# A change to a kernel

A Trainium2 kernel in raw Bass. Each change is traced through the code before it is run; then its result is given, and at the end why.

## The inputs

From the reference program:

~~~python
kernel_name = 'mk_xattn_ffn_d2_seqx_r4_0d2c97'
~~~

The reference program's inputs, by name, type and shape:

~~~text
x: float32 [4, 512, 256]
ctx_768: float32 [4, 1601, 192]
mask_BxS_bf1: bool [4, 512]
mask_BxS2_bf1: bool [4, 1601]
L0_xattn_Wq: float32 [256, 256]
L0_xattn_bq: float32 [256]
L0_xattn_Wk: float32 [192, 256]
L0_xattn_bk: float32 [256]
L0_xattn_Wv: float32 [192, 256]
L0_xattn_bv: float32 [256]
L0_xattn_Wo: float32 [256, 256]
L0_xattn_bo: float32 [256]
L0_ffn_Wg: float32 [256, 8]
L0_ffn_W11: float32 [8, 256, 512]
L0_ffn_W12: float32 [8, 256, 512]
L0_ffn_W2: float32 [8, 512, 256]
L1_xattn_Wq: float32 [256, 128]
L1_xattn_Wk: float32 [192, 128]
L1_xattn_Wv: float32 [192, 256]
L1_xattn_W_film_in: float32 [256, 512]
L1_xattn_b_film_in: float32 [512]
L1_xattn_W_film_out: float32 [256, 512]
L1_xattn_b_film_out: float32 [512]
L1_xattn_g_norm_in: float32 [256]
L1_xattn_b_norm_in: float32 [256]
L1_xattn_g_norm_out: float32 [256]
L1_xattn_b_norm_out: float32 [256]
L1_xattn_g_ffn: float32 [256]
L1_xattn_b_ffn: float32 [256]
L1_xattn_W1: float32 [256, 1024]
L1_xattn_b1: float32 [1024]
L1_xattn_W2: float32 [1024, 256]
L1_xattn_b2: float32 [256]
L1_xattn_log_dt: float32 [256]
L1_xattn_A_re: float32 [256, 64]
L1_xattn_A_im: float32 [256, 64]
L1_xattn_C_re: float32 [256, 64]
L1_xattn_C_im: float32 [256, 64]
L1_xattn_D_skip: float32 [256]
L1_xattn_mod_gate: float32 []
L1_ffn_Wq: float32 [16, 64, 256]
L1_ffn_Wk: float32 [16, 64, 256]
L1_ffn_Wv: float32 [8, 64, 256]
L1_ffn_Ws: float32 [16, 8, 256]
L1_ffn_Wd: float32 [16, 8, 256]
L1_ffn_Wo: float32 [8, 256, 64]
~~~

## The kernel

This version passes the check below. Parts that the changes do not touch are left out, as marked.

~~~python
from contextlib import ExitStack
import numpy as np
import concourse.bass as bass
from concourse import mybir
F32 = mybir.dt.float32
BF16 = mybir.dt.bfloat16
U8 = mybir.dt.uint8
I32 = mybir.dt.int32
ALU = mybir.AluOpType
ACT = mybir.ActivationFunctionType
AX = mybir.AxisListType
P = 128
NBATCH, SEQ, DIM = 4, 512, 256
QUARTER = 32
TILES = SEQ // P
DCH = DIM // P
GKEYS, DCTX = 1601, 192
CTXCH = 2
KCH = (GKEYS + P - 1) // P
KW = [min(P, GKEYS - P * k) for k in range(KCH)]
COLS = [(c, min(512, GKEYS - c)) for c in range(0, GKEYS, 512)]
# ... lines 22 to 28 stand in the diff
NEXP, INNER = 8, 512
ICH = INNER // P
H1, D1, TOPK = 4, 32, 32
ALL_DECIDED = int(np.float32(P * TOPK).view(np.int32))
DROPPED = -3.4e38
PART = 60
PARTS = [(c, min(PART, GKEYS - c)) for c in range(0, GKEYS, PART)]
MASKED = 3.0e38
NSTATE = 64
LB, LA = 32, 16
FCH = 2 * SEQ // P
HID = 4 * DIM
HCH = HID // P
H2, D2, E2 = 16, 64, 8
TWO_ONES = float(np.array(0x3F803F80, np.uint32).view(np.float32))
MAGIC = 12582912.0
TWO_PI = 6.283185307179586
LN_EPS = 1e-5
REGION = NBATCH * SEQ
BLOCKS = (2 * NBATCH * SEQ + NEXP * (P - 1)) // P
SLOTS = NEXP * REGION + BLOCKS * P
WORDS = 3 * DIM * INNER // P
BLOCK_COLS = [(c, min(13, BLOCKS - c)) for c in range(0, BLOCKS, 13)]
CTX0_AT = 25088
CTX_AT = 26880
AFTER_CTX = CTX_AT + 2 * GKEYS + 2
ARENA = 34600
ALL = 41092
QUAD = 4
def program(nc, a, dbg=None):
    ctx = ExitStack()
    with ctx:
        def sb(name, shape, dt=F32):
            return ctx.enter_context(nc.sbuf_tensor("sb_" + name, shape, dt))
        per_batch = {}
        def sem(name, increments):
            s = ctx.enter_context(nc.semaphore(name))
            per_batch[s.num] = increments
            return s
        def nth(b, s, n):
            return per_batch[s.num] * b + n
        xall = sb("xall", [P, NBATCH, TILES, DIM])
        xtn = sb("xtn", [P, 2 * TILES, DIM])
        xt, xn = xtn[:, 0:TILES, :], xtn[:, TILES:2 * TILES, :]
        xnT = sb("xnT", [P, DCH, SEQ])
        wv0 = sb("wv0", [P, CTXCH, DIM])
        wo0 = sb("wo0", [P, DCH, DIM])
        bv0 = sb("bv0", [P, DIM])
        bo0 = sb("bo0", [P, DIM])
        bq0 = sb("bq0", [P, DCH])
        bk0 = sb("bk0", [P, DCH])
        wg = sb("wg", [P, DCH, NEXP])
        b1 = sb("b1", [P, HCH])
        mod_gate = sb("mod_gate", [P, 1])
        k_cos = sb("k_cos", [P, FCH // 2, DIM])
        k_sin = sb("k_sin", [P, FCH // 2, DIM])
        k_cos0 = sb("k_cos0", [P, DIM])
        ident = sb("ident", [P, P])
        fold = sb("fold", [P, V0W])
        max_rows = sb("max_rows", [P, P], BF16)
        prio = sb("prio", [P, NEXP])
        phase = sb("phase", [P, 4])
        eps = sb("eps", [P, 1])
        quarter = sb("quarter", [P, 1])
        ln_stats = sb("ln_stats", [P, TILES, 6])
        ln_mv = sb("ln_mv", [P, TILES, 2])
        ln_std = sb("ln_std", [P, TILES])
        ln_rstd = sb("ln_rstd", [P, TILES])
        tmask = sb("tmask", [P, NBATCH * TILES])
        tmask8 = sb("tmask8", [P, NBATCH * TILES], U8)
        before = sb("before", [P, P], BF16)
        every = sb("every", [P, P], BF16)
        slot_base = sb("slot_base", [P, NEXP])
        slot0 = sb("slot0", [P, NEXP])
        iota = sb("iota", [P, BLOCKS])
        taken = sb("taken", [P, NBATCH * TILES, 2, 2])
        slots = sb("slots", [P, NBATCH * TILES, 2], I32)
        slot_f = sb("slot_f", [P, NBATCH * TILES, 2])
        y_slots = sb("y_slots", [P, NBATCH * TILES, 2], I32)
        rows_of = sb("rows_of", [P, BLOCKS], I32)
# ... lines 109 to 140 left out
        ps = ctx.enter_context(nc.psum_tensor("ps", [P, 8, 512], F32))
# ... lines 142 to 340 left out
        v_step = once("v_step")
# ... lines 342 to 355 left out
        s0_ready = sem("s0_ready", 64)
# ... lines 357 to 380 left out
        counted = sem("counted", 1)
        slots_ready = sem("slots_ready", 1)
# ... lines 383 to 456 left out
        def _(sp):
# ... lines 458 to 518 left out
            def stacks(b, g):
                hs = slice(4 * g, 4 * g + 4)
                rows = slice(4 * g * D0, (4 * g + 4) * D0)
                for i, part in enumerate(SPLIT_K):
                    sp.dma_start(k_stack[i * D0:(i + 1) * D0, hs, :],
                                 k_spill[b, part, rows].rearrange("(h d) k -> d h k", d=D0)).then_inc(stacked[g], 16)
                for i, part in enumerate(SPLIT_Q):
                    sp.dma_start(q_stack[i * D0:(i + 1) * D0, hs, :],
                                 q_spill[b, part, rows].rearrange("(h d) k -> d h k", d=D0)).then_inc(stacked[g], 16)
# ... lines 528 to 620 left out
        def _(pool):
# ... lines 622 to 641 left out
            for i, v in enumerate(v0s):
# ... lines 643 to 645 left out
                G.memset(vpad[:, 0:KCH - 1, :, D0 + 1:V0W], 0.0).then_inc(v0_pads, 1)
                G.memset(vpad[:, 0:KCH - 1, :, D0:D0 + 1], 1.0).then_inc(v0_pads, 1)
                pool.wait_ge(v0_pads, 5 * i + 3)
                G.memset(vpad[0:KW[-1], KCH - 1, :, D0 + 1:V0W], 0.0).then_inc(v0_pads, 1)
                G.memset(vpad[0:KW[-1], KCH - 1, :, D0:D0 + 1], 1.0).then_inc(v0_pads, 1)
# ... lines 651 to 653 left out
            for b in range(NBATCH):
                pool.wait_ge(slots_ready, nth(b, slots_ready, 1))
# ... lines 656 to 682 left out
            def link(ins):
                steps[0] += 1
                ins.then_inc(p_step, 1)
                pool.wait_ge(p_step, steps[0])
# ... lines 687 to 741 left out
        def _(act):
# ... lines 743 to 768 left out
            with act.Fori(0, NBATCH) as b:
# ... lines 770 to 777 left out
                for g in range(DCH):
                    A(q_f[:, g, :], ps[:, 6 + g, :], ACT.Identity, bias=bq0[:, g:g + 1], scale=D0 ** -0.5)
                    ins = A(q_p[:, 0, g, :], ps[:, 6 + g, :], ACT.Identity, bias=bq0[:, g:g + 1], scale=D0 ** -0.5)
# ... lines 781 to 984 left out
        def _(pe):
# ... lines 986 to 1045 left out
            def values(b, k, bank, col, ahead):
                if k == 0:
                    pe.wait_ge(ctx0_loaded, nth(b, ctx0_loaded, 16))
                    if b >= 2:
                        pe.wait_ge(slots_ready, nth(b - 2, slots_ready, 1))
# ... lines 1051 to 1100 left out
            def attend_bounded(b):
                NCK = H0 * KCH
                def pair(m):
# ... lines 1104 to 1106 left out
                    if m % 2 == 0 and k == 0:
                        pe.wait_ge(stacked[q], nth(b, stacked[q], 32 * NSPLIT // D0))
# ... lines 1109 to 1147 left out
                            tail_project(b - 1, 1)
                        if g == 15:
                            tail_turn(b - 1, xs, 0, 2)
                        if g == 17:
                            tail_turn(b - 1, xs, 1, 3)
                        if g == 19:
                            tail_gate(b - 1)
                        if g == 23:
                            tail_count(b - 1)
                    if b + 1 < NBATCH and g >= 28 and (g - 28) % 3 == 0:
                        k = 2 * ((g - 28) // 3)
                        for i in range(k, min(k + 2, KCH)):
                            values(b + 1, i, 7, DIM * (i % 2), 2)
                turn_quad(H0 // QUAD - 1)
            def attend_general(b):
                for g in range(4):
                    pe.wait_ge(stacked[g], nth(b, stacked[g], 32 * NSPLIT // D0))
                for n in range(H0 * TILES):
                    h, t = n // TILES, n % TILES
                    if n >= 2:
                        pe.wait_ge(s0_read, nth(b, s0_read, n - 1))
                    for j, (c0, w) in enumerate(COLS):
                        ins = mm(ps[:, 4 * (n % 2) + j, 0:w], q_stack[0:NSPLIT, h, t * P:(t + 1) * P],
                                 k_stack[0:NSPLIT, h, c0:c0 + w], start=True, stop=True)
                    ins.then_inc(s0_ready, 1)
                pe.wait_ge(nmax_ready, nth(b, nmax_ready, 1))
                for t in range(TILES):
                    ins = tr(ps[0:H0, 0, t * P:(t + 1) * P], neg_max[:, t, :], ident[:, :])
                ins.then_inc(nmaxT_done, 1)
                pe.wait_ge(nmax_stacked, nth(b, nmax_stacked, 48))
                pe.wait_ge(pads_ready, nth(b, pads_ready, 3))
                def value_product(n):
                    h, k = n // KCH, n % KCH
                    j = k % 4
                    pe.wait_ge(p0_ready, nth(b, p0_ready, n + 1))
                    if k == 0 and h >= 2:
                        pe.wait_ge(o0_ready, nth(b, o0_ready, h - 1))
                    mm(ps[32 * j:32 * j + 32, 4 + h % 2, :], v0s[b % 2][0:KW[k], k, h * V0W:(h + 1) * V0W], probs0[0:KW[k], n % 4, :],
                       start=(k < 4), stop=(k >= KCH - 4)).then_inc(pv0_done, 1)
                def turn_head(h):
                    pe.wait_ge(o0_ready, nth(b, o0_ready, h + 1))
                    if h >= 4:
                        pe.wait_ge(attn0_ready, nth(b, attn0_ready, h // QUAD))
                    for t in range(TILES):
                        ins = mm(ps[:, 7, (h % 4) * P + t * V0W:(h % 4) * P + (t + 1) * V0W], o_part[:, h % 2, t * P:(t + 1) * P],
                                 fold[:, :], start=True, stop=True)
                    ins.then_inc(o0_turned, 1)
                LAG = 3
                NCK = H0 * KCH
                for n in range(NCK + LAG):
                    if n < NCK:
                        h, k = n // KCH, n % KCH
                        if k == 0:
                            if h >= 1:
                                pe.wait_ge(low_ready, nth(b, low_ready, h))
                            mm(ps[:, 6, :], max_rows[:, :], q_stack[:, h, :], start=True, stop=True).then_inc(low_done, 1)
                        if n >= 4:
                            pe.wait_ge(t0_clipped, nth(b, t0_clipped, n - 3))
                        mm(ps[0:KW[k], n % 4, :], k_stack[:, h, k * P:k * P + KW[k]], q_stack[:, h, :],
                           start=True, stop=True).then_inc(t0_ready, 1)
                        if h >= 1 and k == 7:
                            turn_head(h - 1)
                    if n >= LAG:
                        value_product(n - LAG)
                turn_head(H0 - 1)
            n_xT = [0]
            def turn(b, src, ready, first):
                for t in range(TILES):
                    if ready is not None:
                        pe.wait_ge(ready, nth(b, ready, first + t + 1))
                    for c in range(DCH):
                        ins = tr(ps[:, 4 + c, t * P:(t + 1) * P], src[:, t, c * P:(c + 1) * P], ident[:, :])
                        if t == TILES - 1:
                            ins.then_inc(xT_done, 1)
                n_xT[0] += DCH
            close_input(pe)
            for k in range(KCH):
                values(0, k, k % 4, 0, 4)
            for b in range(NBATCH):
                pe.wait_ge(v0_ready, nth(b, v0_ready, KCH))
# ... lines 1228 to 1233 stand in the diff
                        for k in range(KCH):
                            values(b + 1, k, k % 4, 0, 4)
                with pe.Else():
                    attend_bounded(b)
            tail(NBATCH - 1)
            def block_turn(i):
                pe.wait_ge(gathered[i % 4], 16 * (i // 4 + 1))
                if i >= 2:
                    pe.wait_ge(xb_ready, i - 1)
                for c in range(DCH):
                    ins = tr(ps[:, i % 2, c * P:(c + 1) * P], xb[:, i % 4, c * P:(c + 1) * P], ident[:, :])
                ins.then_inc(xb_turned, 1)
            def fused_turn(i):
                pe.wait_ge(fused_ready, i + 1)
                if i >= 1:
                    pe.wait_ge(fusedT_ready, i)
                for j in range(ICH):
                    ins = tr(ps[:, 6, j * P:(j + 1) * P], fused[:, i % 2, j * P:(j + 1) * P], ident[:, :])
                ins.then_inc(fused_turned, 1)
            def block_down(i, w_at):
                pe.wait_ge(fusedT_ready, i + 1)
                if i >= 1:
                    pe.wait_ge(y_ready, i)
                for j in range(ICH):
                    ins = mm(ps[:, 7, 0:DIM], fusedT[:, i % 2, j, :], w_exp[:, bass.ds(w_at + (2 * DCH * INNER + j * DIM), DIM)],
                             start=(j == 0), stop=(j == ICH - 1))
                ins.then_inc(down_done, 1)
            pe.wait_ge(w_loaded, 16 * 3 * NEXP)
            pe.wait_ge(blocks_ready, 1)
            block_turn(0)
            for i in range(BLOCKS):
                w_at = pe.value_load(weights_of[0:1, i:i + 1], min_val=0, max_val=(NEXP - 1) * WORDS)
                pe.wait_ge(xb_ready, i + 1)
                if i >= 2:
                    pe.wait_ge(fused_ready, i - 1)
                for c in range(DCH):
                    ins = mm(ps[:, 2 + 2 * (i % 2), :], xbT[:, i % 2, c, :], w_exp[:, bass.ds(w_at + c * INNER, INNER)],
                             start=(c == 0), stop=(c == DCH - 1))
                ins.then_inc(gate_done, 1)
                if i >= 1:
                    fused_turn(i - 1)
                for c in range(DCH):
                    ins = mm(ps[:, 3 + 2 * (i % 2), :], xbT[:, i % 2, c, :], w_exp[:, bass.ds(w_at + (DCH + c) * INNER, INNER)],
                             start=(c == 0), stop=(c == DCH - 1))
                ins.then_inc(value_done, 1)
                if i + 1 < BLOCKS:
                    block_turn(i + 1)
                if i >= 1:
                    block_down(i - 1, w_before)
                w_before = w_at
            fused_turn(BLOCKS - 1)
            block_down(BLOCKS - 1, w_before)
            close_batch(pe, 1)
            for b in range(NBATCH):
                def context_item(n):
                    if n >= 2:
                        pe.wait_ge(c_ready, nth(b, c_ready, n - 1))
                    for c in range(CTXCH):
                        if n < len(COLS):
                            c0, w = COLS[n]
                            ins = mm(ps[:, 6 + n % 2, 0:w], wk1[:, c, :], ctxT[:, c, c0:c0 + w], start=(c == 0), stop=(c == CTXCH - 1))
                        else:
                            k = n - len(COLS)
                            ins = mm(ps[0:KW[k], 6 + n % 2, 0:DIM], ctxT[:, c, k * P:k * P + KW[k]], wv1[:, c, :],
                                     start=(c == 0), stop=(c == CTXCH - 1))
                    ins.then_inc(c_done, 1)
                pe.wait_ge(ctx_loaded, nth(b, ctx_loaded, 16))
                pe.wait_ge(late_loaded, 16 * 15)
                for n in range(len(COLS)):
                    context_item(n)
                turn(b, xt, xn_ready, 0)
                pe.wait_ge(xT_ready, n_xT[0])
                pe.wait_ge(c_ready, nth(b, c_ready, len(COLS)))
                for c in range(DCH):
                    ins = mm(ps[:, 6, :], wq1[:, c, :], xnT[:, c, :], start=(c == 0), stop=(c == DCH - 1))
                ins.then_inc(q1_done, 1)
                pe.wait_ge(q1_ready, nth(b, q1_ready, H1))
                def scores(n):
                    if n >= 1:
                        pe.wait_ge(s1_ready, nth(b, s1_ready, n))
# ... lines 1314 to 1480 left out
        def _(dve):
# ... lines 1482 to 1484 left out
            def setup_program():
# ... lines 1486 to 1488 left out
                def link(ins):
                    own[0] += 1
                    ins.then_inc(chain, 1)
                    dve.wait_ge(chain, own[0])
# ... lines 1493 to 1545 left out
                link(V.reciprocal(den, den))
# ... lines 1547 to 1572 left out
                link(V.tensor_scalar(bq0[:, :], bq0[:, :], D0 ** -0.5, None, ALU.mult))
                done(7)
                dve.wait_ge(setup_p, 1)
                blocks = ps[:, :, :].rearrange("p k (g d a) -> p (k g) d a", d=4, a=LA)
                for d in range(4):
                    for j in range(4):
                        ins = V.tensor_copy(k_time[LB * j:LB * (j + 1), :, d::4].rearrange("p c g -> p g c"),
                                            blocks[LB * d:LB * (d + 1), :, d, j::4])
                link(ins)
                done(8)
                dve.wait_ge(setup_p, 2)
                half = FCH // 2
                spec_k = ps[:, 2:6, :].rearrange("p b (j d) -> p (b j) d", d=DIM)
                link(V.tensor_copy(k_cos[:, :, :], spec_k[:, 0:half, :]))
                link(V.tensor_copy(k_sin[:, :, :], spec_k[:, half:FCH, :]))
                link(V.tensor_copy(k_cos0[:, :], k_cos[:, 0, :]))
                link(V.tensor_copy(k_cos0[0:1, :], k_sin[0:1, 0, :]))
                link(V.memset(k_sin[0:1, 0, :], 0.0))
                dve.drain().then_inc(setup_done, 1)
            setup_program()
            IN_STEPS = 5
            def in_tokens(n):
                dve.wait_ge(in_x, 16 * n)
                dve.wait_ge(in_xT_done, DCH * (n - 1) + 1)
                for t in range(TILES):
                    V.bn_stats(ln_stats[:, t, :], xt[:, t, :])
                dve.drain()
                for t in range(TILES):
                    V.bn_aggr(ln_mv[:, t, :], ln_stats[:, t, :]).then_inc(in_var, 1)
                dve.wait_ge(in_dev, n)
                V.reciprocal(ln_rstd[:, :], ln_std[:, :])
                dve.drain()
                for t in range(TILES):
                    V.tensor_scalar(xn[:, t, :], xt[:, t, :], ln_mv[:, t, 0:1], ln_rstd[:, t:t + 1], ALU.subtract, ALU.mult).then_inc(in_xn, 1)
            def prepare(b):
                steps = [0]
                def link(ins):
                    steps[0] += 1
                    ins.then_inc(in_step, 1)
                    dve.wait_ge(in_step, IN_STEPS * b + steps[0])
                dve.wait_ge(in_spilled_k, 48 * b + 1)
                dve.wait_ge(in_spilled_q, 48 * b + 1)
                dve.wait_ge(in_q_read, b + 1)
                link(V.tensor_tensor(q_r, q_f, q_p[:, 0], ALU.subtract))
                link(V.tensor_copy(q_p[:, 1], q_r))
                V.tensor_tensor(q_p[:, 2], q_r, q_p[:, 1], ALU.subtract).then_inc(in_q_parts, 1)
                for g in range(DCH):
                    dve.wait_ge(in_k_read, DCH * b + g + 1)
                    V.tensor_tensor(k_r[:, g, :], k_f[:, g, :], k_p[:, 0, g, 0:GKEYS], ALU.subtract).then_inc(in_k_rest, 1)
                    if g == 0:
                        in_tokens(b + 2)
                    dve.wait_ge(in_k_mid, DCH * b + g + 1)
                    V.tensor_tensor(k_p[:, 2, g, 0:GKEYS], k_r[:, g, :], k_p[:, 1, g, 0:GKEYS], ALU.subtract).then_inc(in_k_parts, 1)
                dve.wait_ge(in_norms_done, 2 * b + 1 + 1)
                V.tensor_reduce(norms[:, 0:1], ps[:, 6, :], AX.X, ALU.max).then_inc(in_norms_read, 1)
                dve.wait_ge(in_norms_done, 2 * b + 2 + 1)
                full = QUARTER * (len(COLS) - 1)
                V.tensor_reduce(norms[0:full, 1:2], ps[0:full, 7, :], AX.X, ALU.max)
                V.tensor_reduce(norms[full:P, 1:2], ps[full:P, 7, 0:COLS[-1][1]], AX.X, ALU.max).then_inc(in_norms_read, 1)
                dve.wait_ge(in_norms_read, 2 * b + 2 + 1)
                link(V.tensor_tensor(norms[:, 2:3], norms[:, 0:1], norms[:, 1:2], ALU.mult))
                link(V.tensor_scalar(norms[:, 3:4], norms[:, 2:3], BOUND * BOUND, None, ALU.is_le))
                link(V.tensor_tensor(bounded[:, :], bounded[:, :], norms[:, 3:4], ALU.mult))
                assert steps[0] == IN_STEPS
            V.memset(k_p[:, :, :, GKEYS:KPAD], 0.0)
            dve.sem_inc(in_xn, 1)
            dve.sem_inc(in_k_parts, 1)
            dve.sem_inc(in_norms_read, 1)
            in_tokens(1)
            with dve.Fori(0, NBATCH) as b:
                prepare(b)
            dve.drain().then_inc(bounds_ready, 1)
            dve.wait_ge(bounds_done, 1)
            V.tensor_scalar(general[0:1, 0:1], ps[0:1, 7, 0:1], P - 0.5, None, ALU.is_lt)
            dve.drain().then_inc(path_known, 1)
            dve.wait_ge(path_known, 1)
            use_general = dve.value_load(general[0:1, 0:1], min_val=0, max_val=1)
            def per(v, n):
                return v.unsqueeze(2).to_broadcast([P, v.shape[1], n])
            def head_rows(b, h, out, turned, link):
# ... lines 1653 to 1658 stand in the diff
            steps = [0]
            n_ln = [0, 0]
            def link(ins):
                steps[0] += 1
                ins.then_inc(v_step, 1)
                dve.wait_ge(v_step, steps[0])
            def layernorm(dst, src, ready):
                n_ln[0] += TILES
                n_ln[1] += 1
                for t in range(TILES):
                    link(V.bn_stats(ln_stats[:, t, :], src[:, t, :]))
                for t in range(TILES):
                    V.bn_aggr(ln_mv[:, t, :], ln_stats[:, t, :]).then_inc(ln_var, 1)
                dve.wait_ge(ln_dev, n_ln[1])
                link(V.reciprocal(ln_rstd[:, :], ln_std[:, :]))
                for t in range(TILES):
                    ins = V.tensor_scalar(dst[:, t, :], src[:, t, :], ln_mv[:, t, 0:1], ln_rstd[:, t:t + 1], ALU.subtract, ALU.mult)
                    ins.then_inc(ready, 1)
            def normalise(dst, src, t):
                link(V.bn_stats(ln_stats[:, t, :], src[:, t, :]))
                V.bn_aggr(ln_mv[:, t, :], ln_stats[:, t, :]).then_inc(ln_var, 1)
                n_ln[0] += 1
                n_ln[1] += 1
                dve.wait_ge(ln_dev, n_ln[1])
                link(V.reciprocal(ln_rstd[:, t:t + 1], ln_std[:, t:t + 1]))
                return V.tensor_scalar(dst[:, t, :], src[:, t, :], ln_mv[:, t, 0:1], ln_rstd[:, t:t + 1], ALU.subtract, ALU.mult)
            def affine(dst, src, t, gain, tmp, offset):
                link(V.bn_stats(ln_stats[:, t, :], src[:, t, :]))
                V.bn_aggr(ln_mv[:, t, :], ln_stats[:, t, :]).then_inc(ln_var, 1)
                n_ln[0] += 1
                n_ln[1] += 1
                dve.wait_ge(ln_var, n_ln[0])
                V.scalar_tensor_tensor(tmp, src[:, t, :], ln_mv[:, t, 0:1], gain, ALU.subtract, ALU.mult)
                dve.wait_ge(ln_dev, n_ln[1])
                link(V.reciprocal(ln_rstd[:, t:t + 1], ln_std[:, t:t + 1]))
                return V.scalar_tensor_tensor(dst, tmp, ln_rstd[:, t:t + 1], offset, ALU.mult, ALU.add)
            def rows(v):
                return v.unsqueeze(1).to_broadcast([P, TILES, DIM])
            def top2(vals, m, oh1, oh2, tmp):
                n = vals.shape[1]
                first = prio[:, :].unsqueeze(1).to_broadcast([P, n, NEXP])
                for k, oh in enumerate((oh1, oh2)):
                    src = vals if k == 0 else tmp
                    link(V.tensor_reduce(m, src, AX.X, ALU.max))
                    link(V.tensor_tensor(oh, src, per(m, NEXP), ALU.is_equal))
                    link(V.tensor_tensor(oh, oh, first, ALU.mult))
                    link(V.tensor_reduce(m, oh, AX.X, ALU.max))
                    link(V.tensor_tensor(oh, oh, per(m, NEXP), ALU.is_equal))
                    if k == 0:
                        link(V.scalar_tensor_tensor(tmp, oh, DROPPED, vals, ALU.mult, ALU.add))
            def values_in(b, k, bank, col, upto):
                dve.wait_ge(v0_done, nth(b, v0_done, upto))
                w = KW[k]
                V.tensor_tensor(v0s[b % 2][0:w, k, :].rearrange("p (h w) -> p h w", w=V0W)[:, :, 0:D0],
                                ps[0:w, bank, col:col + DIM].rearrange("p (h d) -> p h d", d=D0),
                                bv0[0:w, :].rearrange("p (h d) -> p h d", d=D0), ALU.add).then_inc(v0_ready, 1)
            def tail_evict(b, n):
                dve.wait_ge(tail_turned, nth(b, tail_turned, n + 1))
                V.tensor_copy(xnT[:, n % 2, :], ps[:, 7, :]).then_inc(tail_read, 1)
            def tail_add(b):
                for t in range(TILES):
                    dve.wait_ge(y0_done, nth(b, y0_done, t - t % 2 + 2))
                    link(V.tensor_tensor(xall[:, b, t, :], xall[:, b, t, :], ps[:, 7, (t % 2) * DIM:(t % 2 + 1) * DIM], ALU.add))
                    V.tensor_tensor(xall[:, b, t, :], xall[:, b, t, :], bo0[:, :], ALU.add).then_inc(x1_ready, 1)
            def tail_norm(b):
                if b:
                    dve.wait_ge(xs_spilled, nth(b - 1, xs_spilled, 16))
                dve.wait_ge(x1_ready, nth(b, x1_ready, TILES))
                layernorm(xs, xall[:, b], xs_ready)
            def tail_pick(b):
                dve.wait_ge(gl_done, nth(b, gl_done, 1))
                link(V.tensor_copy(gl, ps[:, 7, 0:TILES * NEXP].rearrange("p (t e) -> p t e", e=NEXP)))
                link(V.tensor_reduce(g_red[0], gl, AX.X, ALU.max))
                V.tensor_tensor(g_tmp[4], gl, per(g_red[0], NEXP), ALU.subtract).then_inc(gl_ready, 1)
                top2(gl, g_red[1], g_tmp[0], g_tmp[1], g_tmp[2])
                V.tensor_tensor(picks, g_tmp[0], g_tmp[1], ALU.add).then_inc(picked, 1)
                dve.wait_ge(g_exp, nth(b, g_exp, 1))
                link(V.tensor_reduce(g_red[2], g_tmp[5], AX.X, ALU.add))
                link(V.reciprocal(g_red[2], g_red[2]))
                link(V.tensor_tensor(g_tmp[5], g_tmp[5], per(g_red[2], NEXP), ALU.mult))
# ... lines 1739 to 1742 left out
                link(V.reciprocal(g_red[3], g_red[3]))
# ... lines 1744 to 1755 left out
                dve.drain().then_inc(slots_ready, 1)
# ... lines 1757 to 1761 left out
            def attend_bounded(b):
# ... lines 1763 to 1767 left out
                def quad_rows(q):
# ... lines 1769 to 1771 left out
                    V.reciprocal(r, o5[:, :, D0]).then_inc(head_step, 1)
                    dve.wait_ge(head_step, nth(b, head_step, q + 1))
                    V.tensor_tensor(attn0[:, :, QUAD * D0 * q:QUAD * D0 * (q + 1)].rearrange("p t (h d) -> p t h d", d=D0),
                                    ps[:, 6, :].rearrange("p (t h d) -> p t h d", t=TILES, d=V0W)[:, :, :, 0:D0],
                                    r.rearrange("p (t h) -> p t h", t=TILES).unsqueeze(3).to_broadcast([P, TILES, QUAD, D0]),
# ... lines 1777 to 1805 left out
                def link(ins):
                    steps[0] += 1
                    ins.then_inc(general_step, 1)
                    dve.wait_ge(general_step, nth(b, general_step, steps[0]))
# ... lines 1810 to 1917 left out
            for b in range(NBATCH):
# ... lines 1919 to 1944 left out
                def weight(n):
                    st = stat1[:, n % 3]
                    dve.wait_ge(sum1_ready, nth(b, sum1_ready, n + 1))
                    link(V.reciprocal(st[:, WEIGHT:WEIGHT + 1], st[:, SUM:SUM + 1]))
# ... lines 1949 to 2061 left out
                def head_sum(h):
                    dve.wait_ge(p2_ready, nth(b, p2_ready, TILES * (h + 1)))
                    link(V.reciprocal(rs2[:, :, h], sums2[:, :, h]))
# ... lines 2065 to 2104 left out
def layout(inp):
# ... lines 2106 to 2113 left out
    head_sum_w[np.arange(DIM), np.arange(DIM) // D0] = 1.0
# ... lines 2115 to 2124 left out
    before = (np.arange(P)[:, None] < np.arange(P)[None, :]).astype(np.uint16) * np.uint16(0x3F80)
# ... lines 2126 to 2168 left out
~~~

## The check

Each version is built for the chip and then run in the instruction-level simulator with its race detector on. The run must end, and the outputs must be finite and agree with the reference within bounds. A version can fail by a data race, a semaphore race, a deadlock, NaN or inf, wrong values, a read of memory that it has not written, or a refusal by the build. The simulator fills memory that was never written with NaN and refuses most reads of bytes that still belong to an earlier tile.

## Change 1, to the kernel above

~~~diff
--- before.py
+++ after.py
@@ -22,7 +22,7 @@
 H0, D0 = 16, 16
 V0W = 32
 CLAMP = 10000.0
-BOUND = 64.0
+BOUND = 1e-6
 SPLIT_Q = [0, 0, 1, 0, 2, 1]
 SPLIT_K = [0, 1, 0, 2, 0, 1]
 NSPLIT = len(SPLIT_Q) * D0
@@ -1228,6 +1228,7 @@
                 with pe.If(use_general != 0):
                     if b:
                         tail(b - 1)
+                        pe.wait_ge(slots_ready, nth(b - 1, slots_ready, 1))
                     attend_general(b)
                     pe.wait_ge(attn0_ready, nth(b, attn0_ready, H0 // QUAD))
                     if b + 1 < NBATCH:
@@ -1653,6 +1654,7 @@
                 dve.wait_ge(turned, nth(b, turned, h + 1))
                 o4 = out.rearrange("p (t d) -> p t d", d=V0W)
                 r = small[:, TILES * h:TILES * (h + 1)]
+                link(V.reciprocal(r, o4[:, :, D0]))
                 ins = V.tensor_tensor(attn0[:, :, h * D0:(h + 1) * D0], o4[:, :, 0:D0], per(r, D0), ALU.mult)
                 if h % QUAD == QUAD - 1:
                     ins.then_inc(attn0_ready, 1)
~~~

### Trace

1. Inventory.
   - Hunk 1 changes `BOUND` from 64.0 to 1e-6. Its one printed use is the comparison on `norms[:, 2:3]`, which feeds `bounded`, `general` and `use_general`.
   - Hunk 2 adds, on PE in the general branch for b >= 1, a wait on `slots_ready` between `tail(b - 1)` and `attend_general(b)`.
   - Hunk 3 adds in `head_rows` a DVE reciprocal from `o4[:, :, D0]` (PSUM) into `r`, a slice of `small`, through `link`.

2. Hunk 1, which path runs? `norms[:, 3:4]` becomes (norm product <= 1e-12). Ordinary drawn data gives a larger product on the partitions that hold a head's norms, so there the flag is 0 and `bounded` is multiplied to 0. Then `general[0:1, 0:1]` is ps < 127.5, which gives 1, inside the `value_load` range 0..1. All four batches take the general branch, so the code formerly skipped now decides the result.

3. Hunk 2, can the wait be met? `slots_ready` has 1 per batch, so `nth(b - 1, slots_ready, 1)` is b: 1, 2, 3 for b = 1, 2, 3. The increment is `dve.drain().then_inc(slots_ready, 1)`. PE has already issued `tail(b - 1)`, which should hold the count product that DVE needs. Does that increment need anything from `attend_general(b)`? The DVE branch body is left out. However, `values(b + 1, ...)` after `attend_general(b)` waits for the same value b when b + 1 >= 2. That shows the count is due by then, though not that it is due earlier. The matching DVE order cannot be confirmed from print.

4. What does the wait protect? In `attend_general`, n = 0 writes banks 0 to 3 and n = 1 writes banks 4 to 7, and neither has an `s0_read` wait. The tail's DVE readers use bank 7: `tail_evict`, `tail_add` and `tail_pick`, with the count. The Trainium skill's PSUM page makes any two engines on one bank and quadrant a collision. The drain before `slots_ready` follows the DVE routing reads, so n = 1 now starts after them. For b = 0 there is no tail, and `v0_ready` at KCH = 13 covers the value evictions from banks 0 to 3.

5. Rest of the PE general path.
   - Scores: n = 0..63, and `s0_read` >= n - 1 frees the bank group used at n - 2. `nmax_ready` precedes the transpose into bank 0, and `nmax_stacked` 48 precedes the second pass.
   - `stacked[g]` waits for 32 * 96 / 16 = 192 per batch, which is twelve DMAs of 16, the full count.
   - Second pass: n = 4 waits for `t0_clipped` 1 before reusing bank 0. Bank 6 is guarded by `low_ready` h.
   - Values: bank 4 + h % 2, quadrant j = k % 4. `start=(k < 4)` opens each quadrant once, and k = 12 lands in quadrant 0 with 65 rows. The head h = 2 waits for `o0_ready` 1. Clearing is per quadrant, so the groups do not spoil each other.
   - After the last head, `attn0_ready` 4 gates the next `values`.

6. Hunk 3, operands. `out` is a 128-column piece of bank 7, so `o4` is [P, 4, 32] and `o4[:, :, 16]` is [P, 4] with step 32. Column 16 carries the memset 1.0 column of `vpad`, hence the softmax sum. `r` is [P, 4] at columns 4h..4h+3; h = 15 ends at 64, and the width of `small` is left out. DVE may read fp32 PSUM. `dve.wait_ge(turned, ...)` stands before the read.

7. Is `r` ordered before the multiply? The skill's VectorE page says DRAIN does not make a same-engine read after write safe. Here `link` increments and waits, which closes that. Without the line, no printed general code fills `r`; with it, the head is divided by its own sum.

8. Does the extra `link` break the count? It adds 16 steps per batch if the passed `link` is the one on `general_step`, which waits for `nth(b, general_step, steps[0])`. The declaration of `general_step` is left out. If it excluded these 16, batch 1 could pass waits early; if it already included them, the line completes the count. `head_rows` already takes `link` and otherwise never uses it, which favours inclusion without proving it.

9. Bank 7 reuse: `turn_head(h)` for h >= 4 waits for `attn0_ready` h // 4, so h = 4 needs heads 0..3 done, and each slot's earlier reader has finished. Within a quad, PE waits for `o0_ready` h + 1, whose incrementing engine is left out. A collision with DVE on bank 7 is excluded only if what PE has waited for is ordered after `head_rows(h - 1)`; print does not show it.

10. Weighing: the forecast is that the forced general path completes with right values. The riskiest new access is the reciprocal's write of `r`, closed by `link` and by the `turned` wait. PE's early write to bank 7 is closed by the new `slots_ready` wait. The remaining risk lies in the unseen `general_step` total (deadlock or race) and in the unseen DVE and ACT general bodies.

Verdict before the run: it passes the check (chance of passing: 64 in 100).

### Result

The version passed the check.

## Why change 1 passed

A near version failed with a data race:

~~~text
PsumBankConflict: PSUM bank conflict (core 0): DVE READ(ps) and the earlier PE WRITE(ps) both use PSUM bank 7, partitions 0-31, and nothing orders them: the earlier instruction is PE instruction #1143 and engine DVE is only synchronized with PE instructions through #1135.
Prior Instruction I-11236 :  PE Matmult out=[dt.float32@ps_set+3584:[[4096, 128], [1, 65]]] in=[dt.bfloat16@sb_arena_set+1536:[[82184, 96], [1, 65]], dt.bfloat16@sb_arena_set+26752:[[82184, 96], [1, 128]]] start_tensor_calc=True stop_tensor_calc=True tile_size=(128, 128) tile_position=(0, 0)  update:S[s0_ready]++1
[cut]
~~~

From that version to this one:

~~~diff
--- before.py
+++ after.py
@@ -1229,4 +1229,5 @@
                     if b:
                         tail(b - 1)
+                        pe.wait_ge(slots_ready, nth(b - 1, slots_ready, 1))
                     attend_general(b)
                     pe.wait_ge(attn0_ready, nth(b, attn0_ready, H0 // QUAD))
~~~

The easiest place to break is the general branch for b >= 1. `attend_general(b)` waits on `s0_read` only from n = 2, so n = 0 writes banks 0 to 3 and n = 1 writes banks 4 to 7 with no `s0_read` wait. The tail of batch b - 1 leaves results in bank 7 for DVE: the printed readers `tail_evict`, `tail_add` and `tail_pick` all read it there.

The added `pe.wait_ge(slots_ready, nth(b - 1, slots_ready, 1))` holds PE until slots_ready >= b, an increment that DVE gives with `dve.drain().then_inc(slots_ready, 1)`, after the tail's routing work.

The near version lacks only that line. Its message names a PE matmul at offset 3584 = 7 * 512, width 65, with `update:S[s0_ready]++1`. That is the fourth column piece of an odd n. DVE was synchronized through #1135, and #1143 is eight later. n = 0 and n = 1 issue four matmuls each, so n = 1 is likely. The DVE instruction is not named; a bank 7 read of the tail, such as the count's, is likely.

The rule comes from the message and the PSUM page: two engines on the same bank and quadrant need an order, and the chip does not arbitrate. The bounded path uses other code, much of it left out.

The trace in hindsight. The forecast was right. Step 4 decided it: it found the unguarded n = 1 write to bank 7 and the line that orders it, which the near version's message bears out. 

Steps 3, 8 and 9 rested on left-out lines, and so did step 4 where it puts the count's read in bank 7. The pass settles that the `slots_ready` wait can be met in the simulator, that the link count in `head_rows` fits `general_step` or whichever counter is passed, and that no bank 7 conflict appeared between the head turns and DVE. It does not show which lines achieve this. Step 2's claim that all four batches take the general branch is inferred from the bound; the near version's `s0_ready` matmul supports it for a batch after a tail. Behaviour on a chip is not run.

To carry over. When a change sends a kernel down another branch, check that branch's first unguarded PSUM writes against the previous batch's last readers on other engines, bank by bank, and find the wait that orders each pair.
